# A change to a kernel

A Trainium2 kernel in raw Bass. Each change is traced through the code before it is run; then its result is given, and at the end why.

## The inputs

The reference program's inputs, by name, type and shape:

~~~text
x: float32 [1024, 512]
src: int32 [17408]
dst: int32 [17408]
L0_gnn_W_rel1: float32 [512, 512]
L0_gnn_b_rel1: float32 [512]
L0_gnn_W_root1: float32 [512, 512]
L0_gnn_W_lin1: float32 [512, 512]
L0_gnn_b_lin1: float32 [512]
L0_gnn_W_rel2: float32 [512, 512]
L0_gnn_b_rel2: float32 [512]
L0_gnn_W_root2: float32 [512, 512]
L0_gnn_W_lin2: float32 [512, 512]
L0_gnn_b_lin2: float32 [512]
L0_mix_ln1_s: float32 [2, 512]
L0_mix_ln1_b: float32 [2, 512]
L0_mix_Wq: float32 [2, 512, 512]
L0_mix_bq: float32 [2, 512]
L0_mix_Wk: float32 [2, 512, 512]
L0_mix_bk: float32 [2, 512]
L0_mix_Wv: float32 [2, 512, 512]
L0_mix_bv: float32 [2, 512]
L0_mix_Wo: float32 [2, 512, 512]
L0_mix_bo: float32 [2, 512]
L0_mix_proj: float32 [2, 256, 64]
L0_mix_ln2_s: float32 [2, 512]
L0_mix_ln2_b: float32 [2, 512]
L0_mix_W1: float32 [2, 512, 2048]
L0_mix_b1: float32 [2, 2048]
L0_mix_W2: float32 [2, 2048, 512]
L0_mix_b2: float32 [2, 512]
L0_ffn_router_w: float32 [512, 8]
L0_ffn_w1: float32 [8, 512, 32]
L0_ffn_b1: float32 [8, 32]
L0_ffn_w2: float32 [8, 32, 512]
L0_ffn_b2: float32 [8, 512]
L0_ffn_gamma: float32 [8, 512]
L0_ffn_beta: float32 [8, 512]
~~~

## The kernel

This version passes the check below. Parts that the changes do not touch are left out, as marked.

~~~python
import concourse.bass as bass
from concourse import mybir
from contextlib import ExitStack
N, D, P = 1024, 512, 128
NT, KT = N // P, D // P
H = 2
NH, DH, M = 8, 64, 256
MT = M // P
E_TOT = 2 * 8192 + 1024
EC = E_TOT // P
GC = 4
EG = EC // GC
EXP, EF = 8, 32
FC = 4
LAYERS = 2
EPS_LN, EPS_MOE, EPS_K = 1e-5, 1e-6, 1e-4
DN = float(DH) ** -0.25
SLOTS, PIECES = 4, 2
MIX_SLOTS = 4 + 2 * FC
GNN_SLOTS = 4
N_SLOTS = LAYERS * MIX_SLOTS + LAYERS * GNN_SLOTS
BANKS = 4
# ... lines 23 to 26 left out
def numbered(names):
    return {name: i for i, name in enumerate(names)}
STEPS = NH // 2 * (NT // 2)
# ... lines 30 to 37 left out
DIAG_ORDER = [name for name in QK_ORDER if name[0] != "n1"]
MIX_A = numbered(
# ... lines 40 to 59 left out
    for what, g in attention_order():
# ... lines 61 to 65 left out
MIX_V = numbered(
# ... lines 67 to 69 left out
    + list(ring_v_attention())
    + [("wo", t) for t in range(NT)]
    + [("g", c, t) for c in range(FC) for t in range(NT)]
)
NA, NV = len(MIX_A), len(MIX_V)
assert NA % BANKS == 0 and NV % BANKS == 0
# ... lines 76 to 91 stand in the diff
        gcol_sb = sb("gcol_sb", [P, LAYERS * 8])
        b1_sb = sb("b1_sb", [P, 2])
        ndiag = sb("ndiag", [P, 2, NT, NH])
        stats = sb("stats", [P, NT, 6])
        mv = sb("mv", [P, 2 * NT, 2])
        vare = sb("vare", [P, 2 * NT])
        rstd = sb("rstd", [P, 2 * NT])
        nhalf = sb("nhalf", [P, 2 * NT])
        kmax = sb("kmax", [P, NH // 2, 2, NT // 2])
        kmax1 = sb("kmax1", [P, NH // 2, 2])
        kall = sb("kall", [P, NH // 2, 2])
# ... lines 103 to 109 stand in the diff
        ends_f = sb("ends_f", [P, 2, EC])
        span_p = sb("span_p", [P, 2, NT])
        span = sb("span", [P, 2, NT])
        bound = sb("bound", [P, 5, NT])
        bound_i = sb("bound_i", [P, 5, NT], i32)
        most_b = sb("most_b", [P, 2, NT])
# ... lines 116 to 118 left out
        KB = 1024
# ... lines 120 to 127 left out
        at = lambda name, shape, dt, region, skip=0: nc.alloc_sbuf_tensor_at(name, shape, dt, offset=offs[region] + skip)
        Whi = at("w_hi", [P, SLOTS, KT, 512], f32r, "slots")
        Wlo = at("w_lo", [P, SLOTS, KT, 512], f32r, "slots", 32 * KB)
        stage = at("stage", [P, 2, 1024], f32, "stage")
        Xm = at("xm", [P, NT, D], f32, "xm")
        hT = at("ht_hi", [P, KT, N], f32r, "ht"), at("ht_lo", [P, KT, N], f32r, "ht", 16 * KB)
# ... lines 134 to 140 left out
        work = at("work", [P, 4, 512], f32, "work")
# ... lines 142 to 152 left out
        group_no = at("group_no", [P, 2, EC], f32, "q", 4 * EC * 4)
        spans = at("spans", [P, 2, NT, EC], f32, "q", 6 * EC * 4)
        hot_src = at("hot_src", [P, GC, N], bf16, "work")
        iota = at("iota", [P, N], f16, "rows")
# ... lines 157 to 179 stand in the diff
        a_full, a_empty = sem("a_full"), sem("a_empty")
        v_full, v_empty = sem("v_full"), sem("v_empty")
        consts_in, x_in, par_in, ends_in, iota_in = (sem(s) for s in
            ("consts_in", "x_in", "par_in", "ends_in", "iota_in"))
        xt_stored, xt_in = sem("xt_stored"), sem("xt_in")
        w_in = [sem("w_in0"), sem("w_in1")]
        w_split = sem("w_split")
        staged, split = sem("staged"), sem("split")
        sq_ready = sem("sq_ready")
        normed = sem("normed")
        var_ready, eps_added, rstd_ready = sem("var_ready"), sem("eps_added"), sem("rstd_ready")
        kmax_ready, kall_ready, kbias_ready = sem("kmax_ready"), sem("kall_ready"), sem("kbias_ready")
        expk_done, vsum_added = sem("expk_done"), sem("vsum_added")
        qbias_ready = sem("qbias_ready")
        bias_added = sem("bias_added")
        v_chain = sem("v_chain")
        p_chain = sem("p_chain")
        hot_ready, hot_used = sem("hot_ready"), sem("hot_used")
        span_ready, span_all, bounds_ready = sem("span_ready"), sem("span_all"), sem("bounds_ready")
        most_ready, most_all, most_loaded = sem("most_ready"), sem("most_all"), sem("most_loaded")
        zeros_ready = sem("zeros_ready")
# ... lines 201 to 207 stand in the diff
        stats_done, x_normed, nkall_done = sem("stats_done"), sem("x_normed"), sem("nkall_done")
        qmax_done, rden_done, ends_done = sem("qmax_done"), sem("rden_done"), sem("ends_done")
# ... lines 210 to 226 stand in the diff
        W_GNN = LAYERS * MIX_SLOTS
        def free(i):
            return i + 1
        def done(i):
            return i + (1 + BANKS)
        def hold(engine):
            engine.sem_inc(held, 1)
        def nodes(t):
            return slice(t * P, (t + 1) * P)
        def half(h):
            return slice(h * 512, (h + 1) * 512)
# ... lines 238 to 242 left out
        def _(sp):
            sp.dma_start(ends_i[:], ends_c).then_inc(ends_in, 16)
            sp.dma_start(group_no[:], group_c.partition_broadcast(P)).then_inc(ends_in, 16)
            sp.dma_start(ident[:], ident_c).then_inc(consts_in, 16)
            sp.dma_start(headmask[:], headmask_c).then_inc(consts_in, 16)
# ... lines 248 to 253 stand in the diff
                for j in range(PIECES):
                    sp.wait_ge(w_split, s * PIECES + (j - 1))
                    sp.dma_start(stage[:, j, :], wstream[s, j]).then_inc(w_in[j], 16)
            load(1)
            sp.wait_ge(split, done(XT - 1))
            for i in range(2):
                sp.dma_start(xt_d[i], xt[i][:].bitcast(f32)).then_inc(xt_stored, 16)
# ... lines 261 to 267 stand in the diff
        def _(pe):
            def mm3(ps, left, right, first, last):
                nc.tensor.matmul(ps, left[0], right[0], start=first, stop=False)
                nc.tensor.matmul(ps, left[0], right[1], start=False, stop=False)
                return nc.tensor.matmul(ps, left[1], right[0], start=False, stop=last)
            def part(tensors, k, columns):
                return tensors[0][:, k, columns], tensors[1][:, k, columns]
            def weight(slot, k, columns=slice(0, 512)):
                return Whi[:, slot, k, columns], Wlo[:, slot, k, columns]
            def bank_a(i, base=0):
                pe.wait_ge(a_empty, base + free(i))
                return psA[:, i % BANKS, :]
            def bank_v(i, base=0):
                pe.wait_ge(v_empty, base + free(i))
                return psV[:, i % BANKS, :]
            def turn(ps, sources, full):
                for n, source in enumerate(sources):
                    last = nc.tensor.transpose(ps[:, nodes(n)], source, ident[:])
                last.then_inc(full, 1)
            def into_t(w, right, m, h, ps):
                for k in range(KT):
                    last = mm3(ps, w(k, nodes(m)), part(right, k, half(h)), k == 0, k == KT - 1)
                return last
            def into_nat(w, left, t, ps):
                for k in range(KT):
                    last = mm3(ps, part(left, k, nodes(t)), w(k), k == 0, k == KT - 1)
# ... lines 294 to 300 stand in the diff
                    pe.wait_ge(x_normed, 4 * (h + 1))
                turn(bank_a(n), [Xm[:, 4 * h + i, nodes(k)] for i in range(4)], a_full)
            def mix_layer(L):
                a0, v0, s0 = L * NA + XT, L * NV, L * NS + XT
                def bank(ring, name):
                    return bank_a(MIX_A[name], a0) if ring == "a" else bank_v(MIX_V[name], v0)
                def written_a(name):
                    pe.wait_ge(a_empty, a0 + done(MIX_A[name]))
                def written_v(name):
                    pe.wait_ge(v_empty, v0 + done(MIX_V[name]))
# ... lines 311 to 315 left out
                def turn_normed(name):
                    which, h, k = name
# ... lines 318 to 328 left out
                for name in QK_ORDER:
# ... lines 330 to 332 left out
                    which, m, h = name
# ... lines 334 to 454 left out
            with pe.Fori(0, LAYERS) as L:
                w0 = L * (GNN_SLOTS * PIECES)
                pe.wait_ge(w_split, w0 + (W_GNN + 2) * PIECES)
                for h in range(H):
                    for m in range(KT):
# ... lines 460 to 462 left out
                        pe.wait_ge(v_empty, L * NT + done(GV + NT - 1))
# ... lines 464 to 468 left out
                        with pe.Else():
                            for t in range(NT):
                                for i in range(2):
                                    nc.tensor.matmul(ps, Pr[i][:, t, nodes(m)].bitcast(f32), adj[:, t, half(h)],
# ... lines 473 to 538 stand in the diff
            for t in range(NT):
                act.dma_start(nat[:, t, :], x[t * P:(t + 1) * P, :]).then_inc(x_in, 16)
            def evacuate(i, n, base_a, base_s, func, own_wait=False, **how):
                act.wait_ge(a_full, base_a + (i + 1))
                act.wait_ge(split, base_s + free(n))
                if own_wait:
                    hold(act)
                nc.scalar.activation(work[:, n % 4, :], psA[:, i % BANKS, :], func, **how).then_inc(a_empty, 1)
            for n in range(XT):
                evacuate(n, n, 0, 0, ACT.Copy)
            def mix_layer(L):
# ... lines 550 to 559 left out
                def column(n):
                    return col_sb[:, n:n + 1]
                n = 0
                for name in QK_ORDER:
# ... lines 564 to 567 left out
                    which, m, h = name
                    i, dest = MIX_A[name], qT if which == "q" else kT
                    bias = column(8 + 4 * (which == "k") + m)
# ... lines 571 to 573 left out
                    nc.scalar.activation(sq[:, n % 2, :], psA[:, i % BANKS, :], ACT.Square,
                                         bias=bias).then_inc(sq_ready, 1)
# ... lines 576 to 578 left out
                def exp_k(pair, first, last):
                    act.wait_ge(kbias_ready, L * (NH // 2) + (pair + 1))
                    for n in range(first, last):
                        j, t = divmod(n, NT)
                        nc.scalar.activation(expk[:, j, t, :], expk[:, j, t, :], ACT.Exp, scale=DN,
                                             bias=kbias[:, pair, j, t:t + 1]).then_inc(expk_done, 1)
                exp_k(0, 0, 2 * NT)
                for g in range(STEPS):
                    pair, s = divmod(g, NT // 2)
                    for j in range(2):
                        i = MIX_A[("ddq", g, j)]
                        act.wait_ge(qbias_ready, L * 2 * STEPS + (2 * g + j + 1))
                        if g:
                            act.wait_ge(v_full, v0 + (MIX_V[("tr", g - 1, j)] + 1))
# ... lines 593 to 599 stand in the diff
                for h in range(H):
                    for k in range(KT):
                        out(("o", h, k), ACT.Copy)
                for c in range(FC):
# ... lines 604 to 611 left out
            def gbias(L, n):
                return gcol_sb[:, bass.ds(L * 8 + n, 1)]
# ... lines 614 to 624 left out
            with act.Fori(0, NT) as b:
# ... lines 626 to 630 left out
                last.then_inc(adj_copied, 1)
                act.wait_ge(bias_added, LAYERS * 2 * NT + NT + 1)
                for s in range(2):
                    act.wait_ge(adj_turned, b * 2 + (s + 1))
# ... lines 635 to 654 stand in the diff
            act.wait_ge(gate_in, 1)
            nc.scalar.activation(gate[:, 1, :], gate[:, 0, :], ACT.Exp).then_inc(gate_exp, 1)
        @block.gpsimd
        def _(pool):
# ... lines 659 to 671 left out
            def inverse_deviation(base, n, columns, eps=EPS_LN):
                pool.wait_ge(var_ready, base + (n + 1))
                hold(pool)
                nc.gpsimd.tensor_scalar(vare[:, columns], mv[:, columns, 1], eps, None, ALU.add).then_inc(eps_added, 1)
                pool.wait_ge(eps_added, base + (n + 1))
                nc.gpsimd.tensor_tensor(rstd[:, columns], vare[:, columns], nhalf[:, columns], ALU.pow).then_inc(rstd_ready, 1)
# ... lines 678 to 731 left out
            pool.wait_ge(normed, NORM_M)
            pool.wait_ge(stats_done, LN_M)
            for t in range(NT):
                nc.gpsimd.tensor_tensor(Xm[:, t, :], Xm[:, t, :], x_again[:, t, :], ALU.add).then_inc(bias_added, 1)
            pool.wait_ge(most_ready, 1)
            nc.gpsimd.partition_all_reduce(most[:], most_p[:], P, RMAX).then_inc(most_all, 1)
            pool.wait_ge(v_full, GV + NT)
            split_weight(W_GNN + 4, 0)
            pool.wait_ge(a_full, GA + 8)
            split_weight(W_GNN + 5, 1)
            pool.wait_ge(a_full, GA + 16)
# ... lines 743 to 750 stand in the diff
            dve.sem_inc(split, BANKS)
            def statistics(source, columns, last_of=4):
                for t in columns:
                    last = nc.vector.bn_stats(stats[:, t % NT, :], source(t))
                    if (t + 1) % last_of == 0:
                        last.then_inc(stats_done, 1)
            def aggregate(columns, count):
                dve.wait_ge(stats_done, count)
                hold(dve)
                for t in columns:
                    last = nc.vector.bn_aggr(mv[:, t, :], stats[:, t % NT, :])
                last.then_inc(var_ready, 1)
            def half_tiles(h):
                return range(4 * h, 4 * h + 4)
# ... lines 765 to 768 left out
            def normalise_half(source, dest, sem_, h, base=0, n=0):
                dve.wait_ge(rstd_ready, base + (n + h + 1))
                for t in half_tiles(h):
                    nc.vector.tensor_scalar(dest[:, t, :], source(t), mv[:, t, 0:1], rstd[:, t:t + 1],
                                            ALU.subtract, ALU.mult).then_inc(sem_, 1)
            def normalise(source, dest, sem_, base=0, n=0):
                deviations(source, base, n)
                for h in range(H):
                    normalise_half(source, dest, sem_, h, base, n)
            def split_block(n, base, hi, lo, after=None):
                dve.wait_ge(a_empty, after)
                nc.vector.tensor_copy(hi, work[:, n % 4, :]).then_inc(high, 1)
                dve.wait_ge(high, base + (n + 1))
                nc.vector.tensor_tensor(lo, work[:, n % 4, :], hi.bitcast(f32), ALU.subtract).then_inc(split, 1)
            steps = [0]
            def then(instruction):
                steps[0] += 1
                instruction.then_inc(v_chain, 1)
                dve.wait_ge(v_chain, steps[0])
# ... lines 788 to 791 left out
            for r in range(2):
                for b in range(NT):
                    last = nc.vector.scalar_tensor_tensor(out=spans[:, r, b, :], in0=block_f[:], scalar=float(b),
# ... lines 795 to 798 left out
            residual = lambda t: Xm[:, t, :]
# ... lines 800 to 809 left out
            def mix_layer(L):
# ... lines 811 to 815 left out
                def split_t(name, tensors, k, h):
                    split_block(MIX_SPLIT[name], s0, tensors[0][:, k, half(h)], tensors[1][:, k, half(h)],
                                after=a0 + done(MIX_A[name]))
# ... lines 819 to 821 left out
                def minus_half_norms(i):
                    which, m, h = DIAG_ORDER[i]
# ... lines 824 to 859 left out
                for what, g in attention_order():
# ... lines 861 to 864 left out
                    for j in range(2):
                        if what == "ctx":
                            ps = job("ctx", g, j)
                            nc.vector.tensor_copy(ctx_sb[:, g % 2, j, :, :],
                                                  ps[:, 0:MT * (DH + 1)].rearrange("p (m d) -> p m d", m=MT)).then_inc(v_empty, 1)
                        elif what == "ddq":
                            i = MIX_A[("ddq", g, j)]
                            dve.wait_ge(a_full, a0 + (i + 1))
# ... lines 873 to 879 stand in the diff
                            ps = job("tr", g, j)
                            if g:
                                dve.wait_ge(v_full, v0 + (MIX_V[("at", g - 1, j)] + 1))
                            nc.vector.tensor_scalar(work[:, 2 + j, :], ps, EPS_K, None, ALU.add).then_inc(v_empty, 1)
                        else:
                            ps = job("at", g, j)[:, 0:2 * (DH + 1)].rearrange("p (t d) -> p t d", t=2)
                            nc.vector.reciprocal(rden[:, g % 2, j, :], ps[:, :, DH * j]).then_inc(rden_done, 1)
                            dve.wait_ge(rden_done, L * 2 * STEPS + (2 * g + j + 1))
                            nc.vector.tensor_tensor(V[:, 2 * s:2 * s + 2, pair, 1 + DH * j:1 + DH * (j + 1)], ps[:, :, 1 - j:1 - j + DH],
                                                    rden[:, g % 2, j, :].unsqueeze(2).to_broadcast([P, 2, DH]),
                                                    ALU.mult).then_inc(v_empty, 1)
# ... lines 891 to 975 left out
            take_p(NT - 1, GV + NT - 1, 0, NT)
            dve.wait_ge(adj_copied, NT + 1)
            nc.vector.tensor_reduce(most_p[:], most_b[:].rearrange("p a b -> p (a b)"), axis=AX.X,
                                    op=ALU.max).then_inc(most_ready, 1)
# ... lines 980 to 1068 stand in the diff
    from concourse.bass_utils import run_bass_kernel_spmd
    a = {k: np.asarray(v) for k, v in inputs.items()}
    g = lambda k: a["L0_gnn_" + k]
    m = lambda k: a["L0_mix_" + k]
    e = lambda k: a["L0_ffn_" + k]
    def slot(w):
        return w.reshape(PIECES, 2, P, 512).transpose(0, 2, 1, 3).reshape(PIECES, P, 1024)
    def columns(v):
        return v.reshape(-1, P).T
    slots = []
# ... lines 1079 to 1083 left out
    w1 = e("w1").transpose(1, 0, 2).reshape(KT, P, EXP * EF).transpose(1, 0, 2).reshape(P, 1024)
# ... lines 1085 to 1089 left out
    hidden = np.arange(2 * P)
    data = {
        "x": a["x"],
        "ends_c": np.stack([a[n].reshape(EC, P).T for n in ("src", "dst")], axis=1),
        "wstream": np.stack(slots),
        "cols": np.stack([np.concatenate([columns(m(n)[l]) for n in ("ln1_s", "ln1_b", "bq", "bk", "ln2_s", "ln2_b", "b1")],
                                         axis=1) for l in range(LAYERS)]),
        "rows": np.stack([np.stack([m(n)[l] for n in ("bv", "bo", "b2")]) for l in range(LAYERS)]),
# ... lines 1098 to 1111 stand in the diff
    aps = {n: nc.dram_tensor(n, v.shape, mybir.dt.from_np(v.dtype), kind="ExternalInput").ap() for n, v in data.items()}
    out = nc.dram_tensor("out", (N, D), f32, kind="ExternalOutput").ap()
    xt_d = nc.dram_tensor("xt_d", (2, P, KT, N), f32, kind="Internal").ap()
    build(nc, xt_d=xt_d, out=out, **aps)
    r = run_bass_kernel_spmd(nc, [data], core_ids=[0])
    return r.results[0]["out"]
~~~

## The check

Each version is built for the chip and then run in the instruction-level simulator with its race detector on. The run must end, and the outputs must be finite and agree with the reference within bounds. A version can fail by a data race, a semaphore race, a deadlock, NaN or inf, wrong values, a read of memory that it has not written, or a refusal by the build. The simulator fills memory that was never written with NaN and refuses most reads of bytes that still belong to an earlier tile.

## Change 1, to the kernel above

~~~diff
--- before.py
+++ after.py
@@ -76,16 +76,28 @@
 MIX_SPLIT = numbered([n for n in MIX_A if n[0] in ("n1", "o", "n2", "f")])
 NS = len(MIX_SPLIT)
 MIX_W = numbered(["q", "k", "v", "o"] + [w for w in FFN_ORDER])
-GNN_A = numbered([(w, h, m) for w in ("g", "l") for h in range(H) for m in range(KT)])
-GNN_V = numbered([("p", t) for t in range(NT)])
+def expert_order():
+    for step in range(NT + NT // 2):
+        if step < NT:
+            yield from (("z", q, step) for q in range(2))
+        if step >= NT // 2:
+            yield from (("gamma", q, step - NT // 2) for q in range(2))
+            yield "beta", step - NT // 2
+EXPERT_V = numbered(
+    ["logits"]
+    + [("hot", q, h) for h in range(H) for q in range(3)]
+    + [("mask", q, m, h) for h in range(H) for q in range(2) for m in range(2)]
+    + list(expert_order())
+)
 def build(nc, x, ends_c, wstream, cols, rows, projt, gcols, b1col, small, w2, ident_c, headmask_c,
-          repl_c, iota_c, group_c, iota8_c, xt_d, out):
+          repl_c, iota_c, group_c, iota8_c, high_c, lin_row_c, xt_d, out):
     ctx = ExitStack()
     with ctx:
         sem = lambda name: ctx.enter_context(nc.semaphore(name))
         sb = lambda name, shape, dt=f32: ctx.enter_context(nc.sbuf_tensor(name, shape, dt))
         ident = sb("ident", [P, P])
-        iota8 = sb("iota8", [P, EXP])
+        iota8 = sb("iota8", [P, 2 * EXP])
+        high_rows = sb("high_rows", [3 * EXP, 2])
         headmask = sb("headmask", [P, 2])
         proj_sb = sb("proj_sb", [P, M])
         col_sb = sb("col_sb", [P, 40])
@@ -103,7 +115,7 @@
         nkall = sb("nkall", [P, NH // 2, 2])
         kbias = sb("kbias", [P, NH // 2, 2, NT])
         qmax = sb("qmax", [P, 2, 2, 2])
-        qbias = sb("qbias", [P, STEPS, 2, 2])
+        qbias = sb("qbias", [P, 4, 2, 2])
         rden = sb("rden", [P, 2, 2, 2])
         vsum = sb("vsum", [P, NH // 2, 2 * (DH + 1)])
         eps_k = sb("eps_k", [P, 1])
@@ -157,23 +169,29 @@
         hot_dst = at("hot_dst", [P, GC, P], bf16, "rows", 2 * KB)
         zeros = at("zeros", [P, P], bf16, "rows", 3 * KB)
         adj_nat = [at("adj_nat0", [P, 512], f32, "ctx"), at("adj_nat1", [P, 512], f32, "rows", 3 * KB + 256)]
-        hsum = at("hsum", [P, KT, N], f32, "q")
+        lin_row = at("lin_row", [P, D], f32, "rows")
+        lin_sum = at("lin_sum", [P, 2, D], f32, "rows", 2 * KB)
         Xf = at("xf", [P, NT, D], f32, "k")
         h1 = at("h1", [P, 2, N], f32, "q")
-        small_sb = at("small_sb", [EXP, 3, D], f32, "q", 8 * KB)
-        repl = at("repl", [EXP, 2 * P], f32, "q", 14 * KB)
+        small_sb = at("small_sb", [3 * EXP, 3, D], f32, "slots")
+        small_hi = at("small_hi", [3 * EXP, 3, D], f32r, "slots", 6 * KB)
+        small_lo = at("small_lo", [3 * EXP, 3, D], f32, "slots", 32 * KB)
+        small_r = at("small_r", [3 * EXP, 3, D], f32r, "slots", 38 * KB)
+        repl = at("repl", [EXP, 2 * P], f32, "slots", 44 * KB)
+        repl_r = at("repl_r", [EXP, 2 * P], f32r, "slots", 45 * KB)
         hm = [at(f"hm{k}", [P, 2, N], f32, "v", 8 * KB * k) for k in range(2)]
-        hotT = [at(f"hot_t{k}", [EXP, N], f32, "v", 16 * KB + 256 + 4 * KB * k) for k in range(3)]
+        hotT = [at(f"hot_t{k}", [3 * EXP, N], f32r, "v", 16 * KB + 256 + 4 * KB * k) for k in range(3)]
         w2_sb = at("w2_sb", [P, 2, D], f32, "v", 28 * KB + 256)
         zz = [at(f"z{k}", [P, NT, D], f32, "ht", 16 * KB * k) for k in range(2)]
         logit = at("logit", [P, NT, EXP], f32, "work")
         best = at("best", [P, NT, 8], f32, "work", 256)
         besti = at("besti", [P, NT, 8], u32, "work", 512)
         bestf = at("bestf", [P, NT, 8], f32, "work", 768)
-        hot = at("hot", [P, 3, NT, EXP], f32, "work", 1024)
-        hotw = at("hotw", [P, NT, EXP], f32, "work", 1792)
+        hot = at("hot", [P, 3, NT, 3 * EXP], f32, "stage")
+        gated = at("gated", [P, 2, NT, EXP], f32, "work", 1024)
+        gated_hi = at("gated_hi", [P, NT, EXP], f32r, "work", 1536)
         gate = at("gate", [P, 4, NT], f32, "work", 2048)
-        gscale = at("gscale", [P, 2, NT], f32, "work", 3264)
+        gscale = at("gscale", [P, 2 * NT], f32, "work", 3264)
         ut = at("ut", [P, 2, D], f32, "work", 4 * KB)
         psA = ctx.enter_context(nc.psum_tensor("ps_a", [P, BANKS, 512], f32))
         psV = ctx.enter_context(nc.psum_tensor("ps_v", [P, BANKS, 512], f32))
@@ -201,7 +219,8 @@
         adj_full, adj_copied, adj_turned, adj_done = (sem(s) for s in
             ("adj_full", "adj_copied", "adj_turned", "adj_done"))
         gate_in, gate_exp = sem("gate_in"), sem("gate_exp")
-        hots_ready, y_ready, stored = sem("hots_ready"), sem("y_ready"), sem("stored")
+        hots_ready, relu_done, summed, stored = sem("hots_ready"), sem("relu_done"), sem("summed"), sem("stored")
+        small_step, lin_row_in = sem("small_step"), sem("lin_row_in")
         rows_in, moe_in = sem("rows_in"), sem("moe_in")
         w_high, high, p_high = sem("w_high"), sem("high"), sem("p_high")
         held = sem("held")
@@ -210,17 +229,13 @@
         XT = H * KT
         A_BASE, V_BASE, S_BASE = XT + LAYERS * NA, LAYERS * NV, XT + LAYERS * NS
         GA = A_BASE
-        MA_T = GA + LAYERS * 16
-        MA_H = MA_T + H * KT
+        MA_T = [GA + LAYERS * 16 - 8 + 6 * h for h in range(H)]
+        MA_H = [i + KT for i in MA_T]
         GV = V_BASE
         GV_X = GV + LAYERS * NT
-        MV_L = GV_X + NT
-        MV_O = MV_L + 1
-        MV_R = MV_O + 6
-        MV_Z = MV_R + 8
-        MV_G = MV_Z + 2 * NT
+        MV = GV_X + NT
         SP_G = S_BASE
-        SP_M = SP_G + LAYERS * 16
+        SP_M = SP_G + LAYERS * 16 - 8
         NORM_X, NORM_MIX = 0, 2 * NT
         NORM_M = LAYERS * NORM_MIX + NT // 2
         LN_FIRST, LN_MIX, LN_M, LN_Y = 2, 4, 4 + 4 * LAYERS, 6 + 4 * LAYERS
@@ -248,6 +263,7 @@
             sp.dma_start(gcol_sb[:], gcols).then_inc(consts_in, 16)
             sp.dma_start(b1_sb[:], b1col).then_inc(consts_in, 16)
             sp.dma_start(iota8[:], iota8_c).then_inc(consts_in, 16)
+            sp.dma_start(high_rows[:], high_c).then_inc(consts_in, 16)
             for j in range(PIECES):
                 sp.dma_start(stage[:, j, :], wstream[0, j]).then_inc(w_in[j], 16)
             def load(s):
@@ -261,7 +277,7 @@
             with sp.Fori(2, N_SLOTS) as s:
                 load(s)
             for t in range(NT):
-                sp.wait_ge(v_empty, done(MV_G + 2 * NT + t))
+                sp.wait_ge(summed, t + 1)
                 sp.dma_start(out[t * P:(t + 1) * P, :], Xm[:, t, :]).then_inc(stored, 16)
             sp.wait_ge(stored, 16 * NT)
         @block.tensor
@@ -294,7 +310,7 @@
                 return last
             def slot_of(n):
                 return lambda k, columns=slice(0, 512): weight(n, k, columns)
-            pe.wait_ge(consts_in, 80)
+            pe.wait_ge(consts_in, 96)
             for n in range(XT):
                 h, k = divmod(n, KT)
                 if k == 0:
@@ -473,66 +489,82 @@
                                                      start=False, stop=False)
                         mm3(ps, weight(1, KT - 1, nodes(m)), part(hT, KT - 1, half(h)), False,
                             True).then_inc(a_full, 1)
-                pe.wait_ge(w_split, w0 + (W_GNN + 3) * PIECES)
-                for h in range(H):
-                    pe.wait_ge(split, L * 16 + done(SP_G + KT * (h + 1) - 1))
-                    for m in range(KT):
-                        into_t(slot_of(2), hT, m, h, bank_a(GA + 8 + h * KT + m, L * 16)).then_inc(a_full, 1)
                 with pe.If(L < LAYERS - 1):
+                    pe.wait_ge(w_split, w0 + (W_GNN + 3) * PIECES)
+                    for h in range(H):
+                        pe.wait_ge(split, L * 16 + done(SP_G + KT * (h + 1) - 1))
+                        for m in range(KT):
+                            into_t(slot_of(2), hT, m, h, bank_a(GA + 8 + h * KT + m, L * 16)).then_inc(a_full, 1)
                     pe.wait_ge(w_split, w0 + (W_GNN + GNN_SLOTS + 1) * PIECES)
                     pe.wait_ge(split, L * 16 + done(SP_G + 15))
                     for t in range(NT):
                         into_nat(slot_of(0), hT, t, bank_v(GV + NT + t, L * NT)).then_inc(v_full, 1)
-            pe.wait_ge(y_ready, KT)
-            for t in range(NT):
-                turn(bank_v(GV_X + t), [hsum[:, k, nodes(t)] for k in range(KT)], v_full)
-            for h in range(H):
+            def turn_experts_input(h):
                 pe.wait_ge(normed, NORM_M + 4 * (h + 1))
                 for k in range(KT):
-                    turn(bank_a(MA_T + h * KT + k), [Xf[:, 4 * h + n, nodes(k)] for n in range(4)], a_full)
+                    turn(bank_a(MA_T[h] + k), [Xf[:, 4 * h + n, nodes(k)] for n in range(4)], a_full)
+            pe.wait_ge(w_split, (N_SLOTS - 1) * PIECES)
+            for t in range(NT):
+                if t % 4 == 0:
+                    pe.wait_ge(split, done(SP_M - 8 + t + 3))
+                into_nat(slot_of(2), hT, t, bank_v(GV_X + t)).then_inc(v_full, 1)
+                if t == NT - 3:
+                    turn_experts_input(0)
             x0 = GNN_SLOTS - 1
             w1 = [w[:, x0, 0:2, :].rearrange("p a b -> p (a b)").rearrange("p (k n) -> p k n", k=KT) for w in (Whi, Wlo)]
             router = [w[:, x0, 2, 0:KT * EXP].rearrange("p (k n) -> p k n", k=KT) for w in (Whi, Wlo)]
+            def expert_bank(*name):
+                return bank_v(MV + EXPERT_V[name if len(name) > 1 else name[0]])
+            def expert_written(*name):
+                pe.wait_ge(v_empty, done(MV + EXPERT_V[name]))
+            def hidden(h):
+                pe.wait_ge(split, done(SP_M + KT * h + 3))
+                for m in range(2):
+                    ps = bank_a(MA_H[h] + m)
+                    for k in range(KT):
+                        last = mm3(ps, part(w1, k, nodes(m)), part(hT, k, half(h)), k == 0, k == KT - 1)
+                    last.then_inc(a_full, 1)
             pe.wait_ge(w_split, N_SLOTS * PIECES)
-            pe.wait_ge(split, done(SP_M + 7))
-            ps = bank_v(MV_L)
+            hidden(0)
+            turn_experts_input(1)
+            ps = expert_bank("logits")
             for t in range(NT):
+                pe.wait_ge(split, done(SP_M + (3 if t < 4 else 7)))
                 for k in range(KT):
                     last = mm3(ps[:, t * EXP:(t + 1) * EXP], part(hT, k, nodes(t)), (router[0][:, k, :], router[1][:, k, :]),
                                k == 0, k == KT - 1)
             last.then_inc(v_full, 1)
-            for m in range(2):
-                for h in range(H):
-                    ps = bank_a(MA_H + 2 * m + h)
-                    for k in range(KT):
-                        last = mm3(ps, part(w1, k, nodes(m)), part(hT, k, half(h)), k == 0, k == KT - 1)
-                    last.then_inc(a_full, 1)
+            hidden(1)
             pe.wait_ge(hots_ready, 1)
-            for q in range(3):
-                for h in range(H):
-                    ps = bank_v(MV_O + 2 * q + h)
+            for h in range(H):
+                for q in range(3):
+                    ps, width = expert_bank("hot", q, h), (2 + q // 2) * EXP
                     for n in range(4):
-                        last = nc.tensor.transpose(ps[0:EXP, nodes(n)], hot[:, q, 4 * h + n, :], ident[:])
+                        last = nc.tensor.transpose(ps[0:width, nodes(n)], hot[:, q, 4 * h + n, 0:width], ident[:])
                     last.then_inc(v_full, 1)
             pe.wait_ge(moe_in, 48)
-            pe.wait_ge(v_empty, done(MV_O + 5))
-            for q in range(2):
-                for m in range(2):
-                    for h in range(H):
-                        nc.tensor.matmul(bank_v(MV_R + 4 * q + 2 * m + h), repl[:, nodes(m)], hotT[q][:, half(h)],
+            pe.wait_ge(small_step, 5)
+            for h in range(H):
+                for q in range(2):
+                    expert_written("hot", q, h)
+                    for m in range(2):
+                        nc.tensor.matmul(expert_bank("mask", q, m, h), repl_r[:, nodes(m)], hotT[q][0:EXP, half(h)],
                                          start=True, stop=True).then_inc(v_full, 1)
-            for q in range(2):
-                pe.wait_ge(v_empty, done(MV_R + 4 * q + 3))
-                for t in range(NT):
-                    ps = bank_v(MV_Z + q * NT + t)
+            for what, *which in expert_order():
+                t = which[-1]
+                ps = expert_bank(what, *which)
+                if what == "z":
+                    q = which[0]
+                    expert_written("mask", q, 1, t // 4)
                     for m in range(2):
                         nc.tensor.matmul(ps, hm[q][:, m, nodes(t)], w2_sb[:, m, :], start=m == 0, stop=False)
-                    nc.tensor.matmul(ps, hotT[q][:, nodes(t)], small_sb[:, 0, :], start=False,
+                    nc.tensor.matmul(ps, hotT[q][0:2 * EXP, nodes(t)], small_r[0:2 * EXP, 0, :], start=False,
                                      stop=True).then_inc(v_full, 1)
-            for q in range(3):
-                for t in range(NT):
-                    nc.tensor.matmul(bank_v(MV_G + q * NT + t), hotT[q][:, nodes(t)], small_sb[:, 1 + q // 2, :],
-                                     start=True, stop=True).then_inc(v_full, 1)
+                elif what == "gamma":
+                    nc.tensor.matmul(ps, hotT[which[0]][0:2 * EXP, nodes(t)], small_r[0:2 * EXP, 1, :], start=True,
+                                     stop=True).then_inc(v_full, 1)
+                else:
+                    nc.tensor.matmul(ps, hotT[2][:, nodes(t)], small_r[:, 2, :], start=True, stop=True).then_inc(v_full, 1)
         @block.scalar
         def _(act):
             act.sem_inc(a_empty, BANKS)
@@ -593,7 +625,7 @@
                         for n in range(2):
                             last = nc.scalar.activation(work[:, j, M * n:M * (n + 1)],
                                                         psA[:, i % BANKS, M * n:M * (n + 1)], ACT.Exp, scale=DN,
-                                                        bias=qbias[:, g, j, n:n + 1])
+                                                        bias=qbias[:, g % 4, j, n:n + 1])
                         last.then_inc(a_empty, 1)
                     if s and pair + 1 < NH // 2:
                         exp_k(pair + 1, (0, 6, 11)[s - 1], (6, 11, 16)[s - 1])
@@ -635,20 +667,21 @@
                     hold(act)
                     nc.scalar.activation(adj[:, 4 * s:4 * s + 4, bass.ts(b, P)],
                                          psA[:, 2 + s, :].rearrange("p (a b) -> p a b", b=P), ACT.Copy).then_inc(adj_done, 1)
+            act.dma_start(lin_row[:], lin_row_c.partition_broadcast(P)).then_inc(lin_row_in, 16)
             with act.Fori(0, LAYERS) as L:
                 for n in range(H * KT):
                     evacuate(GA + n, SP_G + n, L * 16, L * 16, ACT.Identity, True, bias=gbias(L, n % KT))
-                for n in range(H * KT):
-                    evacuate(GA + 8 + n, SP_G + 8 + n, L * 16, L * 16, ACT.Relu, True, bias=gbias(L, 4 + n % KT))
-            act.wait_ge(v_full, MV_L)
+                with act.If(L < LAYERS - 1):
+                    for n in range(H * KT):
+                        evacuate(GA + 8 + n, SP_G + 8 + n, L * 16, L * 16, ACT.Relu, True, bias=gbias(L, 4 + n % KT))
             act.dma_start(small_sb[:], small).then_inc(moe_in, 16)
             act.dma_start(repl[:], repl_c).then_inc(moe_in, 16)
             act.dma_start(w2_sb[:], w2).then_inc(moe_in, 16)
-            for n in range(H * KT):
-                evacuate(MA_T + n, SP_M + n, 0, 0, ACT.Copy)
-            for m in range(2):
-                for h in range(H):
-                    i = MA_H + 2 * m + h
+            for h in range(H):
+                for k in range(KT):
+                    evacuate(MA_T[h] + k, SP_M + KT * h + k, 0, 0, ACT.Copy)
+                for m in range(2):
+                    i = MA_H[h] + m
                     act.wait_ge(a_full, i + 1)
                     nc.scalar.activation(h1[:, m, half(h)], psA[:, i % BANKS, :], ACT.Relu,
                                          bias=b1_sb[:, m:m + 1]).then_inc(a_empty, 1)
@@ -743,8 +776,20 @@
             split_weight(W_GNN + 6, 2)
             split_weight(W_GNN + 7, 3)
             both_halves(0, LN_M)
-            for q in range(2):
-                inverse_deviation(0, LN_Y + q, slice(NT * q, NT * (q + 1)), EPS_MOE)
+            pool.wait_ge(moe_in, 48)
+            pool.wait_ge(consts_in, 96)
+            nc.gpsimd.tensor_copy(small_hi[:], small_sb[:]).then_inc(small_step, 1)
+            pool.wait_ge(small_step, 1)
+            nc.gpsimd.tensor_tensor(small_lo[:], small_sb[:], small_hi[:].bitcast(f32), ALU.subtract).then_inc(small_step, 1)
+            pool.wait_ge(small_step, 2)
+            nc.gpsimd.tensor_scalar(small_lo[:], small_lo[:], high_rows[:, 1:2], None, ALU.mult)
+            nc.gpsimd.tensor_scalar(small_hi[:].bitcast(f32), small_hi[:].bitcast(f32), high_rows[:, 0:1], None,
+                                    ALU.mult).then_inc(small_step, 1)
+            pool.wait_ge(small_step, 3)
+            nc.gpsimd.tensor_tensor(small_r[:], small_hi[:].bitcast(f32), small_lo[:], ALU.add).then_inc(small_step, 1)
+            nc.gpsimd.tensor_copy(repl_r[:], repl[:]).then_inc(small_step, 1)
+            for h in range(H):
+                inverse_deviation(0, LN_Y + h, slice(NT * h, NT * (h + 1)), EPS_MOE)
         @block.vector
         def _(dve):
             dve.sem_inc(v_empty, BANKS)
@@ -873,7 +918,7 @@
                             nc.vector.tensor_reduce(qmax[:, g % 2, j, :], psA[:, i % BANKS, :].rearrange("p (t m) -> p t m", m=M),
                                                     axis=AX.X, op=ALU.max).then_inc(qmax_done, 1)
                             dve.wait_ge(qmax_done, L * 2 * STEPS + (2 * g + j + 1))
-                            nc.vector.scalar_tensor_tensor(out=qbias[:, g, j, :], in0=qmax[:, g % 2, j, :], scalar=-DN,
+                            nc.vector.scalar_tensor_tensor(out=qbias[:, g % 4, j, :], in0=qmax[:, g % 2, j, :], scalar=-DN,
                                                            in1=ndiag[:, 0, 2 * s:2 * s + 2, 2 * pair + j], op0=ALU.mult,
                                                            op1=ALU.add).then_inc(qbias_ready, 1)
                         elif what == "tr":
@@ -980,89 +1025,118 @@
             dve.wait_ge(most_all, 1)
             nc.vector.tensor_copy(most_i[:], most[:]).then_inc(most_loaded, 1)
             with dve.Fori(0, LAYERS) as L:
-                for n in range(2 * H * KT):
-                    stage_, h, m = n // 8, n // KT % H, n % KT
-                    dve.wait_ge(a_full, L * 16 + (GA + 8 * stage_ + KT * h + KT))
-                    split_block(SP_G + n, L * 16, hT[0][:, m, half(h)], hT[1][:, m, half(h)],
-                                after=L * 16 + done(GA + n))
+                def split_stage(stage_):
+                    for h in range(H):
+                        dve.wait_ge(a_full, L * 16 + (GA + 8 * stage_ + KT * (h + 1)))
+                        for m in range(KT):
+                            n = 8 * stage_ + KT * h + m
+                            split_block(SP_G + n, L * 16, hT[0][:, m, half(h)], hT[1][:, m, half(h)],
+                                        after=L * 16 + done(GA + n))
+                split_stage(0)
                 with dve.If(L < LAYERS - 1):
+                    split_stage(1)
                     for t in range(NT):
                         take_p(t, GV + NT + t, L * NT, L * NT + (NT + t + 1))
-            dve.wait_ge(split, done(SP_M - 1))
-            for k in range(KT):
-                nc.vector.tensor_tensor(hsum[:, k, :], hT[0][:, k, :].bitcast(f32), hT[1][:, k, :].bitcast(f32),
-                                        ALU.add).then_inc(y_ready, 1)
+            def split_experts_input(h):
+                for k in range(KT):
+                    n = h * KT + k
+                    split_block(SP_M + n, 0, hT[0][:, k, half(h)], hT[1][:, k, half(h)], after=done(MA_T[h] + k))
+            dve.wait_ge(lin_row_in, 16)
             for t in range(NT):
                 i = GV_X + t
                 dve.wait_ge(v_full, i + 1)
-                nc.vector.tensor_tensor(Xm[:, t, :], psV[:, i % BANKS, :], Xm[:, t, :], ALU.add).then_inc(v_empty, 1)
-            dve.wait_ge(v_empty, done(MV_L - 1))
-            normalise(lambda t: Xm[:, t, :], Xf, normed, 0, LN_M)
-            for n in range(H * KT):
-                h, k = divmod(n, KT)
-                split_block(SP_M + n, 0, hT[0][:, k, half(h)], hT[1][:, k, half(h)], after=done(MA_T + n))
-            dve.wait_ge(v_full, MV_L + 1)
-            dve.wait_ge(split, done(SP_M + 7))
-            nc.vector.tensor_copy(logit[:], psV[:, MV_L % BANKS, 0:NT * EXP].rearrange("p (t e) -> p t e", e=EXP)).then_inc(v_empty, 1)
-            dve.wait_ge(v_empty, done(MV_L))
+                nc.vector.tensor_tensor(lin_sum[:, t % 2, :], psV[:, i % BANKS, :], lin_row[:], ALU.add).then_inc(v_empty, 1)
+                dve.wait_ge(v_empty, done(i))
+                nc.vector.scalar_tensor_tensor(out=Xm[:, t, :], in0=lin_sum[:, t % 2, :], scalar=0.0, in1=Xm[:, t, :],
+                                               op0=ALU.max, op1=ALU.add).then_inc(relu_done, 1)
+                dve.wait_ge(relu_done, t + 1)
+                statistics(residual, [t])
+                if t % 4 == 3:
+                    aggregate(half_tiles(t // 4), LN_M + t // 4 + 1)
+                if t == 4:
+                    normalise_half(residual, Xf, normed, 0, 0, LN_M)
+                if t == NT - 3:
+                    split_experts_input(0)
+            normalise_half(residual, Xf, normed, 1, 0, LN_M)
+            split_experts_input(1)
+            def expert_job(*name):
+                i = MV + EXPERT_V[name if len(name) > 1 else name[0]]
+                dve.wait_ge(v_full, i + 1)
+                return psV[:, i % BANKS, :]
+            def expert_done(*name):
+                dve.wait_ge(v_empty, done(MV + EXPERT_V[name if len(name) > 1 else name[0]]))
+            dve.wait_ge(w_split, N_SLOTS * PIECES)
+            ps = expert_job("logits")
+            nc.vector.tensor_copy(logit[:], ps[:, 0:NT * EXP].rearrange("p (t e) -> p t e", e=EXP)).then_inc(v_empty, 1)
+            expert_done("logits")
             for t in range(NT):
                 last = nc.vector.max(best[:, t, :], logit[:, t, :])
             then(last)
+            nc.vector.tensor_tensor(gate[:, 0, :], best[:, :, 1], best[:, :, 0], ALU.subtract).then_inc(gate_in, 1)
             for t in range(NT):
                 last = nc.vector.max_index(besti[:, t, :], best[:, t, :], logit[:, t, :])
             then(last)
-            nc.vector.tensor_tensor(gate[:, 0, :], best[:, :, 1], best[:, :, 0], ALU.subtract).then_inc(gate_in, 1)
             then(nc.vector.tensor_copy(bestf[:], besti[:]))
             for q in range(2):
                 for t in range(NT):
-                    last = nc.vector.tensor_scalar(hot[:, q, t, :], iota8[:], bestf[:, t, q:q + 1], None, ALU.is_equal)
-            then(last)
+                    last = nc.vector.tensor_scalar(hot[:, q, t, 0:2 * EXP], iota8[:], bestf[:, t, q:q + 1], None, ALU.is_equal)
             dve.wait_ge(gate_exp, 1)
             then(nc.vector.tensor_scalar(gate[:, 2, :], gate[:, 1, :], 1.0, None, ALU.add))
             then(nc.vector.reciprocal(gate[:, 2, :], gate[:, 2, :]))
             then(nc.vector.tensor_tensor(gate[:, 3, :], gate[:, 1, :], gate[:, 2, :], ALU.mult))
-            wide = lambda q: gate[:, 2 + q, :].unsqueeze(2).to_broadcast([P, NT, EXP])
-            nc.vector.tensor_tensor(hotw[:], hot[:, 0, :, :], wide(0), ALU.mult)
-            then(nc.vector.tensor_tensor(hot[:, 2, :, :], hot[:, 1, :, :], wide(1), ALU.mult))
-            then(nc.vector.tensor_tensor(hot[:, 2, :, :], hot[:, 2, :, :], hotw[:], ALU.add))
-            nc.vector.engine_nop().then_inc(hots_ready, 1)
-            for q in range(3):
-                for h in range(H):
-                    i = MV_O + 2 * q + h
-                    dve.wait_ge(v_full, i + 1)
-                    nc.vector.tensor_copy(hotT[q][:, half(h)], psV[0:EXP, i % BANKS, :]).then_inc(v_empty, 1)
-            dve.wait_ge(a_empty, done(MA_H + 3))
             for q in range(2):
-                for m in range(2):
-                    for h in range(H):
-                        i = MV_R + 4 * q + 2 * m + h
-                        dve.wait_ge(v_full, i + 1)
-                        nc.vector.tensor_tensor(hm[q][:, m, half(h)], psV[:, i % BANKS, :], h1[:, m, half(h)],
-                                                ALU.mult).then_inc(v_empty, 1)
-            for q in range(2):
-                for t in range(NT):
-                    i = MV_Z + q * NT + t
-                    dve.wait_ge(v_full, i + 1)
-                    nc.vector.tensor_tensor(zz[q][:, t, :], psV[:, i % BANKS, :], Xf[:, t, :], ALU.add).then_inc(v_empty, 1)
-                dve.wait_ge(v_empty, done(MV_Z + q * NT + NT - 1))
-                columns = range(q * NT, (q + 1) * NT)
-                statistics(lambda c: zz[q][:, c - q * NT, :], columns, NT)
-                aggregate(columns, LN_Y + q + 1)
-            for q in range(2):
-                dve.wait_ge(rstd_ready, LN_Y + q + 1)
-                then(nc.vector.tensor_tensor(gscale[:, q, :], rstd[:, q * NT:(q + 1) * NT], gate[:, 2 + q, :], ALU.mult))
-                for t in range(NT):
-                    i, u = MV_G + q * NT + t, t % 2
-                    then(nc.vector.tensor_scalar(ut[:, u, :], zz[q][:, t, :], mv[:, q * NT + t, 0:1], gscale[:, q, t:t + 1],
-                                                 ALU.subtract, ALU.mult))
-                    dve.wait_ge(v_full, i + 1)
-                    nc.vector.tensor_tensor(ut[:, u, :], psV[:, i % BANKS, :], ut[:, u, :], ALU.mult).then_inc(v_empty, 1)
-                    dve.wait_ge(v_empty, done(i))
-                    then(nc.vector.tensor_tensor(Xm[:, t, :], Xm[:, t, :], ut[:, u, :], ALU.add))
-            for t in range(NT):
-                i = MV_G + 2 * NT + t
-                dve.wait_ge(v_full, i + 1)
-                nc.vector.tensor_tensor(Xm[:, t, :], psV[:, i % BANKS, :], Xm[:, t, :], ALU.add).then_inc(v_empty, 1)
+                last = nc.vector.tensor_tensor(gated[:, q, :, :], hot[:, q, :, 0:EXP],
+                                               gate[:, 2 + q, :].unsqueeze(2).to_broadcast([P, NT, EXP]), ALU.mult)
+            then(last)
+            then(nc.vector.tensor_tensor(gated[:, 0, :, :], gated[:, 0, :, :], gated[:, 1, :, :], ALU.add))
+            then(nc.vector.tensor_copy(gated_hi[:], gated[:, 0, :, :]))
+            for n in range(2):
+                nc.vector.tensor_copy(hot[:, 2, :, n * EXP:(n + 1) * EXP], gated_hi[:].bitcast(f32))
+            nc.vector.tensor_tensor(hot[:, 2, :, 2 * EXP:], gated[:, 0, :, :], gated_hi[:].bitcast(f32),
+                                    ALU.subtract).then_inc(hots_ready, 1)
+            for h in range(H):
+                for q in range(3):
+                    ps, width = expert_job("hot", q, h), (2 + q // 2) * EXP
+                    nc.vector.tensor_copy(hotT[q][0:width, half(h)], ps[0:width, :]).then_inc(v_empty, 1)
+            for h in range(H):
+                dve.wait_ge(a_empty, done(MA_H[h] + 1))
+                for q in range(2):
+                    for m in range(2):
+                        ps = expert_job("mask", q, m, h)
+                        nc.vector.tensor_tensor(hm[q][:, m, half(h)], ps, h1[:, m, half(h)], ALU.mult).then_inc(v_empty, 1)
+            for what, *which in expert_order():
+                ps, t = expert_job(what, *which), which[-1]
+                column = 2 * t + which[0]
+                if what == "z":
+                    q = which[0]
+                    nc.vector.tensor_tensor(zz[q][:, t, :], ps, Xf[:, t, :], ALU.add).then_inc(v_empty, 1)
+                    if q == 1:
+                        expert_done("z", 1, t)
+                        statistics(lambda c: zz[c % 2][:, t, :], range(2 * t, 2 * t + 2), NT)
+                        if t % 4 == 3:
+                            columns = range(NT * (t // 4), NT * (t // 4 + 1))
+                            aggregate(columns, LN_Y + t // 4 + 1)
+                elif what == "gamma":
+                    q = which[0]
+                    if t % 4 == 0 and q == 0:
+                        h = t // 4
+                        dve.wait_ge(rstd_ready, LN_Y + h + 1)
+                        columns = slice(NT * h, NT * (h + 1))
+                        then(nc.vector.tensor_tensor(gscale[:, columns].rearrange("p (t q) -> p t q", q=2),
+                                                     rstd[:, columns].rearrange("p (t q) -> p t q", q=2),
+                                                     gate[:, 2:4, 4 * h:4 * h + 4].rearrange("p q t -> p t q"), ALU.mult))
+                    nc.vector.scalar_tensor_tensor(out=ut[:, q, :], in0=zz[q][:, t, :], scalar=mv[:, column, 0:1], in1=ps,
+                                                   op0=ALU.subtract, op1=ALU.mult).then_inc(v_empty, 1)
+                    if q == 1:
+                        for n in range(2):
+                            expert_done("gamma", n, t)
+                            then(nc.vector.scalar_tensor_tensor(out=Xm[:, t, :], in0=ut[:, n, :],
+                                                                scalar=gscale[:, 2 * t + n:2 * t + n + 1],
+                                                                in1=Xm[:, t, :], op0=ALU.mult, op1=ALU.add))
+                else:
+                    nc.vector.tensor_tensor(Xm[:, t, :], ps, Xm[:, t, :], ALU.add).then_inc(v_empty, 1)
+                    expert_done("beta", t)
+                    nc.vector.engine_nop().then_inc(summed, 1)
 def kernel(**inputs):
     import numpy as np
     import concourse.bacc as bacc
@@ -1098,14 +1172,16 @@
         "projt": np.stack([np.concatenate([m("proj")[l].T] * 2) for l in range(LAYERS)]),
         "gcols": np.concatenate([columns(g(n)) for n in ("b_rel1", "b_lin1", "b_rel2", "b_lin2")], axis=1),
         "b1col": columns(e("b1").reshape(-1)),
-        "small": np.stack([e(n) for n in ("b2", "gamma", "beta")], axis=1),
+        "small": np.tile(np.stack([e(n) for n in ("b2", "gamma", "beta")], axis=1), (3, 1, 1)),
+        "lin_row_c": g("b_lin2"),
+        "high_c": np.stack([np.repeat([1, 0, 1], EXP), np.repeat([0, 1, 0], EXP)], axis=1).astype(np.float32),
         "w2": e("w2").reshape(2, P, D).transpose(1, 0, 2),
         "ident_c": np.eye(P, dtype=np.float32),
         "headmask_c": (np.arange(P)[:, None] // DH == np.arange(2)).astype(np.float32),
         "repl_c": (hidden // EF == np.arange(EXP)[:, None]).astype(np.float32),
         "iota_c": np.arange(N, dtype=np.float16),
         "group_c": np.stack([np.arange(EC) // GC + 1, EG - np.arange(EC) // GC]).astype(np.float32),
-        "iota8_c": np.tile(np.arange(EXP, dtype=np.float32), (P, 1)),
+        "iota8_c": np.tile(np.arange(EXP, dtype=np.float32), (P, 2)),
     }
     nc = bacc.Bacc("TRN2", target_bir_lowering=False, num_devices=1)
     data = {n: np.ascontiguousarray(v) for n, v in data.items()}
~~~

### Trace

1. The hunks, in order.
   - `GNN_V` and `GNN_A` go. `expert_order` and `EXPERT_V` number the V ring.
   - `iota8` grows to 16 columns; `high_rows` is new. `qbias` shrinks from 16 to 4 steps.
   - Overlays: `hsum` goes. `lin_row` and `lin_sum` lie on "rows", `small_*` and `repl*` on "slots", `hot` on "stage", `gated*` on "work". `hotT` becomes f32r with 24 partitions.
   - Semaphores: `relu_done`, `summed`, `small_step` and `lin_row_in` are new; `y_ready` goes.
   - Ring bases: `MA_T`, `MA_H`, `MV`, `SP_M`.
   - SP: one more constant, and `summed` gates the stores.
   - PE: the last linear layer goes node-major and the expert order is interleaved.
   - ACT: `qbias` index, `lin_row` load, `act.If`, earlier expert loads.
   - Pool: hi/lo preparation of `small`. DVE: matching rewrite. Host: new arrays.

2. Is `consts_in` right? The visible loads are ident, headmask, gcol, b1 and iota8, which is 5*16 = 80, the old constant. `high_rows` makes 96, and both PE and Pool wait for 96. `high_c` has shape [24, 2], equal to the tile. Closed.

3. Can `qbias[:, g % 4]` be overwritten before ACT reads it? DVE writes step g after `a_full` for ("ddq", g, j). PE filled that bank only after `a_empty` reached `free(i)`, so ACT has emptied jobs up to i-4. With two ddq jobs a step, i-4 is at earliest the ddq of step g-2. The increment follows both ACT reads of its `qbias`, so step g-4 is long finished.

4. A ring: layer 1 stage 0 ends at GA+23. `MA_T` = [GA+24, GA+30] and `MA_H` = [GA+28, GA+34]. PE issues turn 0 (24..27), hidden 0 (28, 29), turn 1 (30..33), hidden 1 (34, 35). ACT loops over h with T then H, in the same order. Split ring: stage 1 of layer 1 no longer runs on PE, ACT or DVE, all under `L < LAYERS - 1`, so 8+8+8 = 24 splits precede `SP_M` = SP_G+24. The `high` count follows it. Closed.

5. V ring: GV..GV+15 hold p for two layers, GV_X = GV+16, MV = GV+24. `EXPERT_V` has 1 logits, 6 hot (h outside q), 8 mask (h, q, m) and the interleaved list. PE and DVE loop in those orders, and z, gamma and beta run from the same generator on both. No job is skipped.

6. The GV_X loop: does it deadlock? PE for t=5 fills its bank and then waits `normed` for NORM_M+4. DVE at t=3 aggregates with LN_M+1; Pool makes rstd after splitting slots 6 and 7. DVE at t=4 runs `normalise_half(..., 0, ...)`, needing from PE only v_full GV_X+5, already produced. At t=5 DVE waits `a_empty` of MA_T[0]+k, which ACT supplies after PE turns. PE then goes on to t=6 and 7. No cycle.

7. Does `split_experts_input(0)` clobber hT that PE still reads for t=6 and 7? It writes `half(0)`, columns 0..511. `into_nat` for t=6 and 7 reads nodes 768..1023, and DVE has seen v_full for t=5, which covers t=0..3. Half 1 is written after v_full for t=7. The first reads are covered by `done(SP_M - 8 + t + 3)` at t=0 and t=4. Closed.

8. Weights: PE waits for 31*2 = 62 pieces, so slot W_GNN+6 = 30, position 2, is split. `hidden` waits for 64, covering position 3.

9. The "slots" overlay: `small_sb` takes 0..6 KiB, `small_hi` 6..12, `small_lo` 32..38, `small_r` 38..44, `repl` 44..45, `repl_r` 45..46. A slot is 8 KiB, so these touch Whi and Wlo positions 0 and 1 only. Position 0 is last read by the p issued in iteration 0 for layer 1, position 1 by layer 1's g. ACT issues the DMAs after evacuating job GA+23, hence after the last of those matmuls; the Trainium skill says matmuls complete in program order. Pool's writes wait `moe_in` 48 and inherit that. Positions 2 and 3 are not touched.

10. `w2_sb` is now loaded before the removed `act.wait_ge(v_full, MV_L)` point. Its offset counts from "v", whose other tenants are partly left out. Any tenant read by the g matmuls is finished at a_full GA+24. Nothing in the GV_X matmuls reads more than hT and weights. No printed line conflicts.

11. "rows": `lin_row` takes 0..2 KiB over `iota`. The DMA follows ACT's last adjacency block, which follows `adj_turned`, thus PE's use of the last one-hots, whose writers read `iota`. The writer lines are left out. `lin_sum` takes 2..6 KiB over hot_dst, zeros and adj_nat1; DVE writes it after v_full GV_X+1, after PE's transposes. Closed as far as printed.

12. "stage": `hot` is 3*8*24*4 = 2304 bytes. DVE waits `w_split` 64 first, so no later load or split uses the stage. "work": `logit` overlaps work[0]; the removed `split` wait is replaced, since PE waits `done(SP_M + 7)` before the logits v_full that DVE awaits. gated ends at 1536, gated_hi at 1792, and gate starts at 2048.

13. Same-engine reads on DVE, which the Trainium skill (VectorE) calls unsafe without a semaphore. lin_sum: `v_empty done(i)`. Xm: `relu_done`. hot by gated: three `then` steps intervene. gated_hi: `then`. ut: `expert_done("gamma", n, t)`. gscale: `then`. mv mean: rstd_ready LN_Y+h+1 follows var_ready. Xm for the store: `expert_done("beta", t)` and then the nop. All closed.

14. Statistics: z writes columns 2t and 2t+1; `(c+1) % 8 == 0` at c=7 and 15, t=3 and 7, matching the aggregates LN_Y+1 and +2 (15, 16) and Pool's slices 8h..8h+8. gamma t=0 comes at step 4 after z t=3; gamma t=4 at step 8 after z t=7.

15. Pool: `small_step` counts copy 1, lo 2, both scalings 3, sum 4, repl_r 5. Each dependent operation waits; the unmarked `small_lo` scaling precedes the incrementing one on a strict FIFO queue. PE waits 5. Pool touches no PSUM.

16. Arithmetic: rows of `small_r` are [hi, lo, hi]. hotT[0:16] is [one-hot, one-hot], giving hi+lo. hotT[2] is [hi, hi, lo], giving hi·hi + hi·lo + lo·hi. Only `small_r` and `repl_r`, both written as f32r, pair with f32r hotT. hotT columns 16..23 for q<2 are never read. The node-major ReLU is max(ps + b_lin2, 0) + Xm, the old function.

17. PE reads hotT[2] with no wait naming it, but `expert_written("mask", q, 1, t // 4)` is a later count on the same ordered `v_empty`. zz overlays hT; z's v_full follows logits and hidden(1) on PE. Each DVE instruction has at most one PSUM tensor.

18. No fault follows from the printed lines. The riskiest new access is the early split into hT while PE still multiplies from it; `half(0)` against nodes 6 and 7, with the v_full wait for t=5, closes it. The residual risk is in left-out tenants of "rows" and "v". Forecast: it passes.

Verdict before the run: it passes the check (chance of passing: 80 in 100).

### Result

The version passed the check.

## Why change 1 passed

A near version deadlocked:

~~~text
DeadlockException: Deadlock detected!
simulate(): machine quiescent with 48 timeline(s) still parked — deadlock:
  core 0 I-158: parked on SemWait { wait: SyncWait { sync_type: semaphore, id: 147, ant_name: Some("summed"), wait_mode: sem_ge_imm, wait_value: Some(1), wait_reg: None }, receive_overhead_ns: 0 }
  core 0 I-4668: parked on SemWait { wait: SyncWait { sync_type: semaphore, id: 101, ant_name: Some("a_empty"), wait_mode: sem_ge_imm, wait_value: Some(249), wait_reg: None }, receive_overhead_ns: 29 }
~~~

From that version to this one (the hunks that bear on the fault; 3 others are left out):

~~~diff
--- before.py
+++ after.py
@@ -230,6 +230,6 @@
         A_BASE, V_BASE, S_BASE = XT + LAYERS * NA, LAYERS * NV, XT + LAYERS * NS
         GA = A_BASE
-        MA_T = GA + LAYERS * 16 - 8
-        MA_H = MA_T + H * KT
+        MA_T = [GA + LAYERS * 16 - 8 + 6 * h for h in range(H)]
+        MA_H = [i + KT for i in MA_T]
         GV = V_BASE
         GV_X = GV + LAYERS * NT
@@ -521,5 +521,5 @@
                 pe.wait_ge(split, done(SP_M + KT * h + 3))
                 for m in range(2):
-                    ps = bank_a(MA_H + 2 * h + m)
+                    ps = bank_a(MA_H[h] + m)
                     for k in range(KT):
                         last = mm3(ps, part(w1, k, nodes(m)), part(hT, k, half(h)), k == 0, k == KT - 1)
@@ -678,9 +678,9 @@
             act.dma_start(repl[:], repl_c).then_inc(moe_in, 16)
             act.dma_start(w2_sb[:], w2).then_inc(moe_in, 16)
-            for n in range(H * KT):
-                evacuate(MA_T + n, SP_M + n, 0, 0, ACT.Copy)
             for h in range(H):
+                for k in range(KT):
+                    evacuate(MA_T[h] + k, SP_M + KT * h + k, 0, 0, ACT.Copy)
                 for m in range(2):
-                    i = MA_H + 2 * h + m
+                    i = MA_H[h] + m
                     act.wait_ge(a_full, i + 1)
                     nc.scalar.activation(h1[:, m, half(h)], psA[:, i % BANKS, :], ACT.Relu,
~~~

The A ring breaks if job numbers differ from PE's issue order. PE issues `turn_experts_input(0)`, `hidden(0)`, `turn_experts_input(1)`, `hidden(1)`. With `6 * h` in `MA_T` and `MA_H = [i + KT for i in MA_T]` these are GA+24..27, 28..29, 30..33 and 34..35. `hidden(0)` waits for `free(GA+28)` = GA+29, met once GA+24 is evacuated. ACT's loop over `h` consumes in that order.

In the near version `hidden(0)` took GA+32, so `bank_a` waited for `a_empty` GA+33, meaning job GA+28 emptied. GA+28 belonged to the second turn, which PE issues only after `hidden(0)`. Jobs up to GA+27, with the `BANKS` = 4 that ACT adds at the start, give GA+32 in all, one short.

The message's 249 equals GA+33 if GA is 216; `NA` = 104 is left out, so this is likely. DVE's `done(GA+28)` is also GA+33, and the message does not name the engine of I-4668. The wait on `summed` for 1 is SP's first store, downstream. The rule comes from the code: `free(i)` requires job i-4 emptied. That the edit cures this deadlock is shown by the pass. A chip run of the near version is not run, but its semaphore wait is unsatisfiable there too.

The trace in hindsight. The forecast was right. Step 4 decided it: it lists "turn 0 (24..27), hidden 0 (28, 29), turn 1 (30..33), hidden 1 (34, 35)" and ACT's matching order. It does not work out the `free` value, GA+29, which also holds. Step 6 closes the other possible cycle, inside the GV_X loop. No step that bears on the result proved false. Step 16 misnames an axis in "hotT columns 16..23": the rows never read for q<2 are partitions 16..23, while the columns of `hotT` are nodes and are read.

Steps 10 and 11 rested on left-out tenants of "v" and "rows". The pass settles those doubts for the simulator only.

To carry over. When producer work on a bank ring is interleaved anew, check that job indices rise in the producer's issue order and that the consumer follows it, because `free(i)` waits on job i-4.
